# A change to a kernel

A Trainium2 kernel in Tile for eight cores. Each change is traced through the code before it is run; then its result is given, and at the end why.

## The inputs

From the reference program:

~~~python
kernel_name = 'mk_macaron_d1_jaxref_r8_b293f8'
~~~

The reference program's inputs, by name, type and shape, before any split over the cores:

~~~text
L0_attn_x: bfloat16 [2, 2048, 128]
L0_attn_rope_cos: bfloat16 [508, 4]
L0_attn_rope_sin: bfloat16 [508, 4]
L0_attn_wq: bfloat16 [128, 128]
L0_attn_wk: bfloat16 [128, 128]
L0_attn_wv: bfloat16 [128, 128]
L0_attn_wo: bfloat16 [128, 128]
L0_attn_q_norm_w: bfloat16 [8]
L0_attn_k_norm_w: bfloat16 [8]
L0_ffn_gate_w: bfloat16 [8, 128]
L0_ffn_w_gate: bfloat16 [8, 128, 176]
L0_ffn_w_up: bfloat16 [8, 128, 176]
L0_ffn_w_down: bfloat16 [8, 176, 128]
L0_ffn_sw_gate: bfloat16 [128, 176]
L0_ffn_sw_up: bfloat16 [128, 176]
L0_ffn_sw_down: bfloat16 [176, 128]
L0_ffn_shared_gate_w: bfloat16 [1, 128]
~~~

## The kernel

This version passes the check below.

~~~python
import math
import numpy as np
import ml_dtypes
import concourse.tile as tile
import concourse.bass as bass
from concourse import mybir
A = mybir.ActivationFunctionType
O = mybir.AluOpType
AX = mybir.AxisListType
BF = mybir.dt.bfloat16
F16 = mybir.dt.float16
F32 = mybir.dt.float32
I32 = mybir.dt.int32
GROUPS = [list(range(8))]
NCH = 13
SHIFT = 50.0
BG = 1.8
def input_shard_spec():
    return {}
def _selector():
    s = np.zeros((9, NCH * 128), np.float32)
    for i in range(1584):
        s[i // 176, i] = 1.0
    return s.astype(ml_dtypes.bfloat16)
def _rope_pad():
    t = np.zeros((64, 8), np.float32)
    t[:, 0:4] = 1.0
    return t.astype(ml_dtypes.bfloat16)
class Kern:
    def __init__(self, tc, ins, outs, cp, wp, pp):
        self.tc, self.nc, self.ins, self.out = tc, tc.nc, ins, outs[0]
        self.cp, self.wp, self.pp = cp, wp, pp
    def ps(self, tag, shape, dt, name):
        return self.pp.tile(shape, dt, name=name, tag=tag, bufs=3 if tag == "S" else 1)
    def identity(self):
        nc, cp = self.nc, self.cp
        ones = self.ones = cp.tile([128, 128], F32, name="ones")
        nc.gpsimd.memset(ones[:], 1.0)
        self.mhalf = cp.tile([128, 64], F32, name="mhalf")
        nc.gpsimd.memset(self.mhalf[:], -0.5)
        warm = cp.tile([128, 1], F32, name="warm")
        nc.scalar.activation(warm[:], ones[:, 0:1], A.Silu)
        self.id32 = cp.tile([128, 128], F32, name="id32")
        nc.gpsimd.affine_select(out=self.id32[:], in_=ones[:], compare_op=O.is_equal, fill=0.0, base=0,
                                pattern=[[-1, 128]], channel_multiplier=1)
        self.id16 = cp.tile([128, 128], F16, name="id16")
        nc.gpsimd.tensor_copy(self.id16[:], self.id32[:])
        self.idb = cp.tile([128, 128], BF, name="idb")
        nc.gpsimd.tensor_copy(self.idb[:], self.id32[:])
    def consts(self):
        nc, cp, ins = self.nc, self.cp, self.ins
        with self.tc.high_priority():
            self.identity()
        self.x0 = []
        warm = self.pewarm = cp.tile([128, 512], BF, name="pe_warm")
        nc.vector.memset(warm[:], 0.0)
        pw = self.ps("S", [128, 2, 512], F32, "pe_warm_out")
        for _ in range(16):
            nc.tensor.matmul(pw[:, 0, :], warm[:, 0:128], warm[:], start=True, stop=True)
        pids, pida = nc.sync.partition_id(), nc.scalar.partition_id()
        x = ins["L0_attn_x"]
        self.wg = cp.tile([128, NCH * 128], BF, name="wg")
        self.wu = cp.tile([128, NCH * 128], BF, name="wu")
        gw = self.gw = cp.tile([9, 128], BF, name="gw")
        nc.gpsimd.dma_start(out=gw[0:8, :], in_=ins["L0_ffn_gate_w"][:, :])
        nc.gpsimd.dma_start(out=gw[8:9, :], in_=ins["L0_ffn_shared_gate_w"][:, :])
        for h in range(2):
            xb = cp.tile([128, 2, 128], BF, name=f"xb{h}")
            ends = x[h].rearrange("(s q) c -> s q c", q=512)[0::3]
            nc.sync.dma_start(out=xb[:, 0, :], in_=ends[:, bass.ds(pids * 64, 64), :])
            e, pid = (nc.sync, pids) if h else (nc.scalar, pida)
            e.dma_start(out=xb[:, 1, :], in_=x[h, bass.ds(pid * 128 + 512, 128), :])
            self.x0.append(xb)
            if not h:
                for e0 in (0, 4):
                    for eng, w, n in ((nc.scalar, self.wg, "L0_ffn_w_gate"), (nc.sync, self.wu, "L0_ffn_w_up")):
                        eng.dma_start(out=w[:, 176 * e0:176 * e0 + 704].rearrange("p (e i) -> p e i", e=4), in_=ins[n][e0:e0 + 4].rearrange("e h i -> h e i"))
                nc.scalar.dma_start(out=self.wg[:, 1408:1584], in_=ins["L0_ffn_sw_gate"][:, :])
                nc.sync.dma_start(out=self.wu[:, 1408:1584], in_=ins["L0_ffn_sw_up"][:, :])
        self.sel = cp.tile([128, NCH * 128], BF, name="sel")
        nc.vector.memset(self.sel[:], 0.0)
        selt = self.nc.inline_tensor(_selector(), name="selt")
        nc.gpsimd.dma_start(out=self.sel[0:9, :], in_=selt[:, :])
        self.wd = cp.tile([128, NCH, 128], BF, name="wd")
        nc.sync.dma_start(out=self.wd[:, 0:11, :], in_=ins["L0_ffn_w_down"].rearrange("e i h -> (e i) h").rearrange("(c p) h -> p c h", p=128))
        nc.sync.dma_start(out=self.wd[:, 11, :], in_=ins["L0_ffn_sw_down"][0:128, :])
        nc.sync.dma_start(out=self.wd[0:48, 12, :], in_=ins["L0_ffn_sw_down"][128:176, :])
        wraw = self.wraw = cp.tile([128, 4, 128], BF, name="wraw")
        for i, n in enumerate(("wq", "wk", "wv", "wo")):
            nc.sync.dma_start(out=wraw[:, i, :], in_=ins["L0_attn_" + n][:, :])
        nw = cp.tile([128, 2, 8], BF, name="nw")
        for i, n in enumerate(("q_norm_w", "k_norm_w")):
            nc.gpsimd.dma_start(out=nw[:, i, :], in_=ins["L0_attn_" + n][:].unsqueeze(0).broadcast_to([128, 8]))
        dram = self.nc.dram_tensor("rope_tab", [512, 8], BF)
        padt = self.nc.inline_tensor(_rope_pad(), name="rope_pad")
        nc.gpsimd.dma_start(out=dram[0:4, :], in_=padt[0:4, :])
        nc.gpsimd.dma_start(out=dram[4:512, 0:4], in_=ins["L0_attn_rope_cos"][:, :])
        nc.gpsimd.dma_start(out=dram[4:512, 4:8], in_=ins["L0_attn_rope_sin"][:, :])
        pidg = nc.gpsimd.partition_id()
        rb = cp.tile([128, 8], BF, name="rb")
        nc.gpsimd.dma_start(out=rb[0:64, :], in_=padt[:, :])
        nc.gpsimd.dma_start(out=rb[64:128, :], in_=dram[bass.ds(pidg * 64, 64), :])
        self.cos = cp.tile([128, 8], F32, name="cos")
        self.sin = cp.tile([128, 8], F32, name="sin")
        c4 = self.cos[:].rearrange("p (d two) -> p d two", two=2)
        s4 = self.sin[:].rearrange("p (d two) -> p d two", two=2)
        for i in range(2):
            nc.gpsimd.tensor_copy(c4[:, :, i], rb[:, 0:4])
        nc.gpsimd.tensor_scalar(s4[:, :, 0], rb[:, 4:8], -1.0, None, op0=O.mult)
        nc.gpsimd.tensor_copy(s4[:, :, 1], rb[:, 4:8])
        self.wqk = cp.tile([128, 2, 16, 8], F32, name="wqk")
        nc.gpsimd.tensor_scalar(self.wqk[:, 0], nw[:, 0:1, :].broadcast_to([128, 16, 8]), 1.0 / math.sqrt(8.0), None, op0=O.mult)
        nc.gpsimd.tensor_copy(self.wqk[:, 1], nw[:, 1:2, :].broadcast_to([128, 16, 8]))
        self.wcos = cp.tile([128, 2, 16, 8], F32, name="wcos")
        self.wsin = cp.tile([128, 2, 16, 8], F32, name="wsin")
        for a in range(2):
            nc.gpsimd.tensor_tensor(self.wcos[:, a], self.wqk[:, a], self.cos[:].unsqueeze(1).broadcast_to([128, 16, 8]), op=O.mult)
            for i in range(2):
                nc.gpsimd.tensor_tensor(self.wsin[:, a, :, i::2], self.wqk[:, a, :, 1 - i::2], self.sin[:, i::2].unsqueeze(1).broadcast_to([128, 16, 4]), op=O.mult)
        self.qtok, self.ktok, self.vown, self.kall, self.vall, self.kown = [], [], [], [], [], []
        for h in range(2):
            q = cp.tile([128, 2, 4, 4, 32], F16, name=f"qtok{h}")
            k = cp.tile([128, 2, 2, 4, 32], F16, name=f"ktok{h}")
            v = cp.tile([128, 2, 16, 9], F16, name=f"vown{h}")
            nc.gpsimd.memset(q[:], 0.0)
            nc.gpsimd.memset(k[:], 0.0)
            nc.gpsimd.memset(k[:, :, :, :, 16], 1.0)
            nc.gpsimd.memset(v[:, :, :, 8], 1.0)
            self.qtok.append(q)
            self.ktok.append(k)
            self.vown.append(v)
            self.kown.append([cp.tile([128, 256], F16, name=f"kown{h}{t}") for t in range(2)])
            self.kall.append([cp.tile([128, 8, 256], F16, name=f"kall{h}{t}") for t in range(2)])
            self.vall.append(cp.tile([128, 8, 2 * 16 * 9], F16, name=f"vall{h}"))
        self.cTs = [cp.tile([128, 256], F16, name=f"cT{i}") for i in range(2)]
        self.qz = [cp.tile([128, 4, 4, 64], F16, name=f"qz{i}") for i in range(2)]
        for z in self.cTs:
            nc.vector.memset(z[:], 0.0)
        for z in self.qz:
            nc.gpsimd.memset(z[:], 0.0)
        self.nc_ = 0
        self.hold = self.tail = False
        self.gwT = None
    def prep_gate(self):
        nc, cp, gw = self.nc, self.cp, self.gw
        pt = self.ps("pv", [128, 9], BF, "pt_gw")
        nc.tensor.transpose(pt[:], gw[:], self.idb[0:9, 0:9])
        self.gwT = cp.tile([128, 9], BF, name="gwT")
        nc.vector.tensor_copy(self.gwT[:, 0:8], pt[:, 0:8])
        nc.vector.tensor_scalar(self.gwT[:, 8:9], pt[:, 8:9], 0.5, None, op0=O.mult)
    def prep_weights(self):
        nc, cp, wraw = self.nc, self.cp, self.wraw
        pw = self.ps("pv", [128, 4, 128], BF, "pt_w")
        for i in range(4):
            nc.tensor.transpose(pw[:, i, :], wraw[:, i, :], self.idb[:])
        self.wqkvo = cp.tile([128, 512], BF, name="wqkvo")
        nc.vector.tensor_copy(self.wqkvo[:], pw[:].rearrange("p a b -> p (a b)"))
    def rsqrt(self, x, scale, eps, n, pre, power=False, pool=True, fill=()):
        nc, wp = self.nc, self.wp
        v = wp.tile([128, n], F32, name=pre + "_rv", tag=f"rs_v{n}", bufs=2)
        nc.vector.tensor_scalar(v[:], x, scale, eps, op0=O.mult, op1=O.add)
        y = wp.tile([128, n], F32, name=pre + "_rs", tag=f"rs_y{n}", bufs=2)
        if power:
            nc.gpsimd.tensor_tensor(y[:], v[:], self.mhalf[:, 0:n], op=O.pow)
            return y
        sh = wp.tile([128, n], I32, name=pre + "_sh", tag=f"rs_sh{n}", bufs=2)
        nc.vector.tensor_scalar(sh[:], v[:].bitcast(I32), 1, None, op0=O.logical_shift_right)
        nc.vector.tensor_scalar(y[:].bitcast(I32), sh[:], -1.0, float(0x5F3759DF), op0=O.mult, op1=O.add)
        t = wp.tile([128, n], F32, name=pre + "_t", tag=f"rs_t{n}", bufs=2)
        if n > 2 and pool:
            g = nc.gpsimd
            for _ in range(2):
                g.tensor_tensor(t[:], y[:], y[:], op=O.mult)
                g.tensor_tensor(t[:], t[:], v[:], op=O.mult)
                g.tensor_scalar(t[:], t[:], -0.5, 1.5, op0=O.mult, op1=O.add)
                g.tensor_tensor(y[:], y[:], t[:], op=O.mult)
            return y
        fill = iter(fill)
        for _ in range(2):
            nc.vector.tensor_tensor(t[:], y[:], y[:], op=O.mult)
            next(fill, int)()
            nc.vector.scalar_tensor_tensor(t[:], v[:], -0.5, t[:], op0=O.mult, op1=O.mult)
            next(fill, int)()
            nc.vector.scalar_tensor_tensor(y[:], t[:], 1.5, y[:], op0=O.add, op1=O.mult)
            next(fill, int)()
        return y
    def ln_steps(self, x, pre, split, res):
        nc, wp = self.nc, self.wp
        g = nc.gpsimd
        st = wp.tile([128, 2, 6], F32, name=pre + "_st", tag="ln_st", bufs=2)
        mv = wp.tile([128, 2, 2], F32, name=pre + "_mv", tag="ln_mv", bufs=2)
        for j in range(2):
            nc.vector.bn_stats(st[:, j, :], x[:, j, :])
        yield 0.3
        for j in range(2):
            nc.vector.bn_aggr(mv[:, j, :], st[:, j, :])
        rs = self.rsqrt(mv[:, :, 1], 1.0, 1e-5, 2, pre, True)
        yield 0.3, 0.8
        hi = wp.tile([128, 2, 128], F16, name=pre + "_hi", tag="ln_hi", bufs=2)
        if not split:
            for j in range(2):
                nc.vector.tensor_scalar(hi[:, j, :], x[:, j, :], mv[:, j, 0:1], rs[:, j:j + 1], op0=O.subtract, op1=O.mult)
            res.append((hi, None))
            yield 0.4, 0.4
            return
        xn = wp.tile([128, 2, 128], F32, name=pre + "_xn", tag="ln_xn", bufs=2)
        for j in range(2):
            nc.vector.tensor_scalar(xn[:, j, :], x[:, j, :], mv[:, j, 0:1], rs[:, j:j + 1], op0=O.subtract, op1=O.mult)
        yield 0.4
        nc.vector.tensor_copy(hi[:], xn[:])
        lo = wp.tile([128, 2, 128], F16, name=pre + "_lo", tag="ln_lo", bufs=2)
        g.tensor_tensor(lo[:], xn[:], hi[:], op=O.subtract)
        res.append((hi, lo))
        yield 0.3, 0.8
    def gating(self, lg, pre, bg, tag="m"):
        nc, wp = self.nc, self.wp
        e = nc.gpsimd if bg else nc.vector
        t8 = wp.tile([128, 2, 8], F32, name=pre + "_t8", tag="f_t8", bufs=2)
        for j in range(2):
            nc.vector.max(t8[:, j, :], lg[:, j, 0:8])
        yield 0.2
        nb = wp.tile([128, 2], F32, name=pre + "_nb", tag="f_nb", bufs=2)
        e.tensor_tensor(nb[:], t8[:, :, 0], t8[:, :, 1], op=O.add)
        e.tensor_scalar(nb[:], nb[:], -0.5, None, op0=O.mult)
        e.memset(t8[:, :, 2:8], 3.0e38)
        yield 0.3, 0.8
        rp = wp.tile([128, 2, 8], F32, name=pre + "_rp", tag="f_rp", bufs=2)
        for j in range(2):
            nc.vector.match_replace(rp[:, j, :], t8[:, j, :], lg[:, j, 0:8], -3.0e38)
        mk = wp.tile([128, 2, 9], F32, name=pre + "_mk", tag="f_mk", bufs=2)
        e.memset(mk[:], 1.0)
        nc.vector.tensor_tensor(mk[:, :, 0:8], rp[:], lg[:, :, 0:8], op=O.not_equal)
        th = wp.tile([128, 2, 9], F32, name=pre + "_th", tag="f_th", bufs=2)
        for j in range(2):
            nc.scalar.activation(th[:, j, 0:8], lg[:, j, 0:8], A.Tanh, bias=nb[:, j:j + 1], scale=1.0)
        nc.scalar.activation(th[:, :, 8], lg[:, :, 8], A.Tanh)
        yield 0.4, 1.0
        c = wp.tile([128, 2, 9], F16, name=pre + "_c", tag="f_c", bufs=2)
        nc.vector.scalar_tensor_tensor(c[:], th[:], 1.0, mk[:], op0=O.add, op1=O.mult)
        yield 0.2, 0.4
        pc = self.ps(tag, [9, 256], F16, pre + "_pc")
        for j in range(2):
            nc.tensor.transpose(pc[:, j * 128:(j + 1) * 128], c[:, j, :], self.id16[:])
        self.cT = self.cTs[self.nc_ % 2]
        self.nc_ += 1
        nc.vector.tensor_copy(self.cT[0:9, :], pc[:])
        yield 0.6
    def spread(self, cT, pre):
        nc = self.nc
        d = nc.dram_tensor(pre + "_cd", [9, 256], F16)
        nc.sync.dma_start(out=d[:, :], in_=cT[0:9, :])
        cb = self.cp.tile([128, NCH, 256], F16, name=pre + "_cb")
        for e in range(9):
            a, end = 176 * e, 176 * e + 176
            while a < end:
                n = min(end, (a // 128 + 1) * 128) - a
                nc.sync.dma_start(out=cb[a % 128:a % 128 + n, a // 128, :], in_=d[e:e + 1, :].broadcast_to([n, 256]))
                a += n
        return cb
    def ffn_bg(self, x, y, pre):
        bg = True
        nc, wp = self.nc, self.wp
        res = []
        yield from self.ln_steps(x, pre, True, res)
        hi, lo = res[0]
        pt = self.ps("m", [128, 4, 128], F16, pre + "_pt")
        for j in range(2):
            nc.tensor.transpose(pt[:, j, :], hi[:, j, :], self.id16[:])
        xT = wp.tile([128, 4, 128], F16, name=pre + "_xT", tag="f_xT", bufs=2)
        for j in range(2):
            nc.tensor.transpose(pt[:, 2 + j, :], lo[:, j, :], self.id16[:])
        nc.vector.tensor_copy(xT[:], pt[:])
        xhT = xT[:, 0:2, :].rearrange("p a b -> p (a b)")
        yield 0.6, 0.3
        pl = self.ps("m", [128, 2, 16], F32, pre + "_pl")
        for j in range(2):
            nc.tensor.matmul(pl[:, j, 0:9], xT[:, j, :], self.gwT[:], start=True, stop=False)
            nc.tensor.matmul(pl[:, j, 0:9], xT[:, 2 + j, :], self.gwT[:], start=False, stop=True)
        lg = wp.tile([128, 2, 9], F32, name=pre + "_lg", tag="f_lg", bufs=2)
        nc.vector.tensor_copy(lg[:], pl[:, :, 0:9])
        yield 0.6, 0.2
        yield from self.gating(lg, pre, bg)
        cT = self.cT
        hh = wp.tile([128, NCH, 256], F16, name=pre + "_h", tag="f_h", bufs=2)
        cb = self.spread(cT, pre)
        for c0 in range(0, NCH, 2):
            n = min(2, NCH - c0)
            rows = 128 if n == 2 else 48
            def mm(w, rhs, name):
                if self.tail:
                    p = self.ps("S", [128, 2, 512], F32, f"{pre}_{name}{c0}")[:, 0, :]
                    for i in range(n):
                        cc = c0 + i
                        nc.tensor.matmul(p[0:rows, i * 256:(i + 1) * 256], w[:, cc * 128:cc * 128 + rows], rhs, start=True, stop=True)
                    return p[0:rows, 0:n * 256]
                p = self.ps("m", [128, 512], F32, f"{pre}_{name}{c0}")
                self.cols += 512
                for i in range(n):
                    cc = c0 + i
                    nc.tensor.matmul(p[0:rows, i * 256:(i + 1) * 256], w[:, cc * 128:cc * 128 + rows], rhs, start=True, stop=True)
                return p[0:rows, 0:n * 256]
            def tl(name):
                return wp.tile([128, 512], F16, name=f"{pre}_{name}{c0}", tag="f_" + name, bufs=2)[0:rows, 0:n * 256]
            hv = hh[0:rows, c0:c0 + n, :].rearrange("p a b -> p (a b)")
            sg = tl("sgb")
            G = mm(self.wg, xhT, "g")
            if self.tail:
                nc.scalar.activation(sg, G, A.Silu)
                yield 0
                U = mm(self.wu, xhT, "u")
                nc.vector.tensor_tensor(hv, U, sg, op=O.mult)
                yield 0
                continue
            th = tl("th")
            def act(th=th, sg=sg, G=G):
                nc.scalar.activation(th, G, A.Tanh, scale=0.5)
                nc.vector.scalar_tensor_tensor(sg, th, 1.0, G, op0=O.add, op1=O.mult)
            self.deferred.append(act)
            yield 9.0, 1.0
            U = mm(self.wu, xhT, "u")
            nc.vector.scalar_tensor_tensor(hv, U, 0.5, sg, op0=O.mult, op1=O.mult)
            yield 9.0
        for c0 in range(0, NCH, 4):
            m = min(4, NCH - c0)
            rows = 128 if m == 4 else 48
            hv = hh[0:rows, c0:c0 + m, :]
            nc.vector.tensor_tensor(hv, hv, cb[0:rows, c0:c0 + m, :], op=O.mult)
            yield 0.3
        po = self.ps("pv" if self.tail else "m", [128, 2, 128], F32, pre + "_po")
        self.hold = True
        for j in range(2):
            for cc in range(NCH):
                rows = 128 if cc < 12 else 48
                nc.tensor.matmul(po[:, j, :], hh[0:rows, cc, j * 128:(j + 1) * 128], self.wd[0:rows, cc, :], start=(cc == 0), stop=(cc == NCH - 1))
                self.cols += 128
                if cc in (4, 8, 12) and (cc, j) != (12, 1):
                    yield 0.9
        nc.vector.scalar_tensor_tensor(y, po[:], 0.25, x[:], op0=O.mult, op1=O.add)
        self.hold = False
        yield 0.4
    def ffn_fg(self, x, y, pre, power=True, late=False, tail=False):
        nc, wp, V = self.nc, self.wp, self.nc.vector
        st = wp.tile([128, 2, 6], F32, name=pre + "_st", tag="ln_st", bufs=2)
        mv = wp.tile([128, 2, 2], F32, name=pre + "_mv", tag="ln_mv", bufs=2)
        for j in range(2):
            V.bn_stats(st[:, j, :], x[:, j, :])
        for j in range(2):
            V.bn_aggr(mv[:, j, :], st[:, j, :])
        rs = self.rsqrt(mv[:, :, 1], 1.0, 1e-5, 2, pre, power)
        yield
        if self.gwT is None:
            self.prep_gate()
        hi = wp.tile([128, 2, 128], F16, name=pre + "_hi", tag="ln_hi", bufs=2)
        for j in range(2):
            V.tensor_scalar(hi[:, j, :], x[:, j, :], mv[:, j, 0:1], rs[:, j:j + 1], op0=O.subtract, op1=O.mult)
        yield
        pt = self.ps("S" if late else "m", [128, 4, 128], F16, pre + "_pt")
        xT = wp.tile([128, 4, 128], F16, name=pre + "_xT", tag="f_xT", bufs=2)
        for j in range(2):
            nc.tensor.transpose(pt[:, j, :], hi[:, j, :], self.id16[:])
        V.tensor_copy(xT[:, 0:2], pt[:, 0:2])
        xhT = xT[:, 0:2, :].rearrange("p a b -> p (a b)")
        hh = wp.tile([128, NCH, 256], F16, name=pre + "_h", tag="f_h", bufs=2)
        G, S, C, U = {}, {}, {}, {}
        pool = range(7) if late else (2, 4) if tail else ()
        copied = range(7) if late else (1, 2, 3, 4)
        def span(p):
            n = 2 if p < 6 else 1
            return 2 * p, n, 128 if n == 2 else 48
        def issue(p):
            c0, n, rows = span(p)
            gu = G[p] = self.ps("S", [128, 2, 512], F32, f"{pre}_gu{p}")
            for a, w in ((0, self.wg), (1, self.wu)):
                for i in range(n):
                    cc = c0 + i
                    nc.tensor.matmul(gu[0:rows, a, i * 256:(i + 1) * 256], w[:, cc * 128:cc * 128 + rows], xhT, start=True, stop=True)
            S[p] = wp.tile([128, 512], F16, name=f"{pre}_sg{p}", tag="f_sgl" if late else "f_sg", bufs=7)
            nc.scalar.activation(S[p][0:rows, 0:n * 256], gu[0:rows, 0, 0:n * 256], A.Silu)
            U[p] = gu[0:rows, 1, 0:n * 256]
            if p in copied:
                U[p] = wp.tile([128, 512], F16, name=f"{pre}_su{p}", tag="f_su", bufs=7)[0:rows, 0:n * 256]
                nc.scalar.copy(U[p], gu[0:rows, 1, 0:n * 256])
        def mult(p):
            c0, n, rows = span(p)
            hv = hh[0:rows, c0:c0 + n, :].rearrange("p a b -> p (a b)")
            e = nc.gpsimd if p in pool else V
            e.tensor_tensor(hv, U[p], S[p][0:rows, 0:n * 256], op=O.mult)
        def spread(c0, copy=True):
            m = min(4, NCH - c0)
            rows = 128 if m == 4 else 48
            CB = self.ps("S", [128, 2, 512], F32, f"{pre}_cb{c0}")
            cv = CB[:].rearrange("p a b -> p (a b)")
            for i in range(m):
                cc = c0 + i
                nc.tensor.matmul(cv[0:rows, i * 256:(i + 1) * 256], self.sel[:, cc * 128:cc * 128 + rows], self.cT[:], start=True, stop=True)
            C[c0] = cv[0:rows, 0:m * 256]
            if copy:
                cs = wp.tile([128, 4, 256], F16, name=f"{pre}_cs{c0}", tag="f_cs", bufs=2)
                C[c0] = cs[0:rows, 0:m].rearrange("p a b -> p (a b)")
                nc.scalar.copy(C[c0], cv[0:rows, 0:m * 256])
        def weigh(c0):
            m = min(4, NCH - c0)
            rows = 128 if m == 4 else 48
            hv = hh[0:rows, c0:c0 + m, :].rearrange("p a b -> p (a b)")
            V.tensor_tensor(hv, hv, C[c0], op=O.mult)
        def down(c0):
            for j in range(2):
                for cc in range(c0, min(c0 + 4, NCH)):
                    rows = 128 if cc < 12 else 48
                    nc.tensor.matmul(po[j][:, 0:128], hh[0:rows, cc, j * 128:(j + 1) * 128], self.wd[0:rows, cc, :], start=(cc == 0), stop=(cc == 11))
        def low():
            xn = wp.tile([128, 2, 128], F32, name=pre + "_xn", tag="ln_xn", bufs=2)
            for j in range(2):
                V.tensor_scalar(xn[:, j, :], x[:, j, :], mv[:, j, 0:1], rs[:, j:j + 1], op0=O.subtract, op1=O.mult)
            lo = wp.tile([128, 2, 128], F16, name=pre + "_lo", tag="ln_lo", bufs=2)
            V.tensor_tensor(lo[:], xn[:], hi[:], op=O.subtract)
            return lo
        def rest():
            lo = low()
            yield
            pt = self.ps("m", [128, 4, 128], F16, pre + "_pt2")
            for j in range(2):
                nc.tensor.transpose(pt[:, 2 + j, :], lo[:, j, :], self.id16[:])
            V.tensor_copy(xT[:, 2:4], pt[:, 2:4])
            yield 0.6, 0.3
            pl = self.ps("m", [128, 2, 16], F32, pre + "_pl")
            for j in range(2):
                nc.tensor.matmul(pl[:, j, 0:9], xT[:, j, :], self.gwT[:], start=True, stop=False)
                nc.tensor.matmul(pl[:, j, 0:9], xT[:, 2 + j, :], self.gwT[:], start=False, stop=True)
            lg = wp.tile([128, 2, 9], F32, name=pre + "_lg", tag="f_lg", bufs=2)
            V.tensor_copy(lg[:], pl[:, :, 0:9])
            yield 0.6, 0.2
            yield from self.gating(lg, pre, True)
            C["cb"] = self.spread(self.cT, pre)
            yield 0.1, 8.0
        def rest2():
            cb = C["cb"]
            for c0 in range(0, NCH, 4):
                m = min(4, NCH - c0)
                rows = 128 if m == 4 else 48
                hv = hh[0:rows, c0:c0 + m, :]
                V.tensor_tensor(hv, hv, cb[0:rows, c0:c0 + m, :], op=O.mult)
                yield 0.2
            po = self.ps("m", [128, 2, 128], F32, pre + "_po")
            self.hold = True
            for j in range(2):
                for cc in range(NCH):
                    rows = 128 if cc < 12 else 48
                    nc.tensor.matmul(po[:, j, :], hh[0:rows, cc, j * 128:(j + 1) * 128], self.wd[0:rows, cc, :], start=(cc == 0), stop=(cc == NCH - 1))
                    self.cols += 128
                    if cc in (4, 8, 12) and (cc, j) != (12, 1):
                        yield 0.9
            V.scalar_tensor_tensor(y[:], po[:], 0.25, x[:], op0=O.mult, op1=O.add)
            self.hold = False
            yield 0.4, 0.3
        yield
        if late:
            self.rest, self.rest2 = rest, rest2
            for p in range(7):
                issue(p)
                mult(p)
                yield
            return
        pw = self.ps("pv", [128, 512], F32, pre + "_warm")
        def warm(n):
            for _ in range(n):
                nc.tensor.matmul(pw[:, 0:256], self.pewarm[:, 0:128], self.pewarm[:, 0:256], start=True, stop=True)
        issue(0)
        issue(1)
        lo = low()
        for j in range(2):
            nc.tensor.transpose(pt[:, 2 + j, :], lo[:, j, :], self.id16[:])
        issue(2)
        V.tensor_copy(xT[:, 2:4], pt[:, 2:4])
        mult(0)
        pl = self.ps("m", [128, 2, 16], F32, pre + "_pl")
        for j in range(2):
            nc.tensor.matmul(pl[:, j, 0:9], xT[:, j, :], self.gwT[:], start=True, stop=False)
            nc.tensor.matmul(pl[:, j, 0:9], xT[:, 2 + j, :], self.gwT[:], start=False, stop=True)
        lg = wp.tile([128, 2, 9], F32, name=pre + "_lg", tag="f_lg", bufs=2)
        warm(3)
        issue(3)
        V.tensor_copy(lg[:], pl[:, :, 0:9])
        yield
        g = self.gating(lg, pre, False)
        next(g)
        next(g)
        next(g)
        mult(1)
        warm(3)
        issue(4)
        mult(2)
        warm(3)
        issue(5)
        yield
        next(g)
        mult(3)
        run(g)
        warm(3)
        issue(6)
        mult(4)
        warm(3)
        po = [self.ps(t, [128, 512], F32, f"{pre}_po{t}") for t in ("m", "pv")]
        spread(0, False)
        mult(5)
        spread(4)
        mult(6)
        yield
        spread(8)
        weigh(0)
        down(0)
        spread(12, False)
        weigh(4)
        weigh(12)
        down(4)
        down(12)
        yield
        weigh(8)
        down(8)
        for j in range(2):
            V.scalar_tensor_tensor(y[:, j], po[j][:, 0:128], 0.25, x[:, j, :], op0=O.mult, op1=O.add)
        yield
    def qkv(self, x, h, bg):
        nc, wp, e = self.nc, self.wp, self.nc.vector
        pre = f"a{h}"
        if bg:
            res = []
            yield from self.ln_steps(x, pre, False, res)
            hi = res[0][0]
        else:
            st = wp.tile([128, 2, 6], F32, name=pre + "_st", tag="ln_st", bufs=2)
            mv = wp.tile([128, 2, 2], F32, name=pre + "_mv", tag="ln_mv", bufs=2)
            for j in range(2):
                e.bn_stats(st[:, j, :], x[:, j, :])
            for j in range(2):
                e.bn_aggr(mv[:, j, :], st[:, j, :])
            rs = self.rsqrt(mv[:, :, 1], 1.0, 1e-5, 2, pre, True)
            yield
            hi = wp.tile([128, 2, 128], F16, name=pre + "_hi", tag="ln_hi", bufs=2)
            for j in range(2):
                e.tensor_scalar(hi[:, j, :], x[:, j, :], mv[:, j, 0:1], rs[:, j:j + 1], op0=O.subtract, op1=O.mult)
        pt = self.ps("m", [128, 2, 128], F16, pre + "_pt")
        for j in range(2):
            nc.tensor.transpose(pt[:, j, :], hi[:, j, :], self.id16[:])
        xT = wp.tile([128, 2, 128], F16, name=pre + "_xT", tag="a_xT", bufs=2)
        nc.vector.tensor_copy(xT[:], pt[:])
        yield 0.6, 0.3
        raw = wp.tile([128, 2, 384], F32, name=pre + "_raw", tag="a_raw", bufs=1)
        sq = wp.tile([128, 2, 256], F32, name=pre + "_sq", tag="a_sq", bufs=1)
        if bg:
            for j in range(2):
                p = self.ps("m", [128, 512], F32, f"{pre}_qkv{j}")
                nc.tensor.matmul(p[:, 0:384], xT[:, j, :], self.wqkvo[:, 0:384], start=True, stop=True)
                nc.vector.tensor_copy(raw[:, j], p[:, 0:384])
                yield 0.8
            nc.gpsimd.tensor_copy(self.vown[h][:, :, :, 0:8], raw[:, :, 256:384].rearrange("p j (h d) -> p j h d", d=8))
            nc.vector.tensor_tensor(sq[:], raw[:, :, 0:256], raw[:, :, 0:256], op=O.mult)
            yield 0.4
        else:
            ps = [self.ps("m", [128, 512], F32, pre + "_qkv0"), self.ps("pv", [128, 512], F32, pre + "_qkv1")]
            for j in range(2):
                nc.tensor.matmul(ps[j][:, 0:384], xT[:, j, :], self.wqkvo[:, 0:384], start=True, stop=True)
        ph = "p (h d) -> p h d"
        def roped(a):
            src = [(raw[:, j] if bg or not a else ps[j][:])[:, 128 * a:128 * a + 128].rearrange(ph, d=8) for j in range(2)]
            pr = wp.tile([128, 2, 16, 8], F32, name=f"{pre}{a}_pr", tag="a_pr", bufs=4)
            t1 = wp.tile([128, 16, 8], F32, name=f"{pre}{a}_t1", tag="a_t1", bufs=2)
            t2 = wp.tile([128, 16, 8], F32, name=f"{pre}{a}_t2", tag="a_t2", bufs=2)
            ops = [(t1[:], src[0], self.wcos[:, a], O.mult)]
            ops += [(t2[:, :, i::2], src[0][:, :, 1 - i::2], self.wsin[:, a, :, i::2], O.mult) for i in range(2)]
            ops += [(pr[:, 1], src[1], self.wqk[:, a], O.mult), (pr[:, 0], t1[:], t2[:], O.add)]
            return pr, [lambda o=o, x=x, y=y, op=op: e.tensor_tensor(o, x, y, op=op) for o, x, y, op in ops]
        kr, kops = roped(1)
        if not bg:
            for j in range(2):
                nc.scalar.activation(sq[:, j, :], ps[j][:, 0:256], A.Square)
                for f in (kops[0:3], kops[3:4])[j]:
                    f()
            for j in range(2):
                nc.scalar.copy(raw[:, j, 0:128], ps[j][:, 0:128])
            for j in range(2):
                nc.scalar.copy(self.vown[h][:, j, :, 0:8], ps[j][:, 256:384].rearrange("p (h d) -> p h d", d=8))
            kops[4]()
            yield
        ss = wp.tile([128, 2, 2, 16], F32, name=pre + "_ss", tag="a_ss", bufs=2)
        for a in range(2):
            nc.vector.tensor_reduce(ss[:, a], sq[:, :, 128 * a:128 * a + 128].rearrange("p j (h d) -> p j h d", d=8), axis=AX.X, op=O.add)
        qr, qops = roped(0)
        rs = self.rsqrt(ss[:].rearrange("p a j h -> p (a j h)"), 0.125, 1e-6, 64, pre, False, bg, () if bg else qops)
        rs = rs[:].rearrange("p (a j h) -> p a j h", a=2, j=2)
        if not bg:
            yield
        if bg:
            yield 0.6
            for f in kops:
                f()
            yield 0.6
            for f in qops:
                f()
            yield 0.6, 2.0
        for j in range(2):
            o = self.ktok[h][:, j].rearrange("p t g c -> p (t g) c")[:, :, 0:16].rearrange("p a (s d) -> p a s d", s=2)
            e.tensor_tensor(o, kr[:, j].rearrange("p (a s) d -> p a s d", s=2), rs[:, 1, j].rearrange("p (a s) -> p a s", s=2).unsqueeze(3).broadcast_to([128, 8, 2, 8]), op=O.mult)
        if bg:
            yield 0.4, 0.5
            pk = self.ps("m", [128, 2, 256], F16, pre + "_pk")
            pk = [pk[:, t] for t in range(2)]
        else:
            pk = [self.ps(tag, [128, 256], F16, f"{pre}_pk{tag}")[:] for tag in ("m", "pv")]
        for t in range(2):
            for j in range(2):
                nc.tensor.transpose(pk[t][:, j * 128:(j + 1) * 128], self.ktok[h][:, j, t].rearrange("p g c -> p (g c)"), self.id16[:])
        for t in range(2):
            nc.vector.tensor_copy(self.kown[h][t][:], pk[t])
        self.exchange(h)
        yield 0.8
        for hg in range(4):
            t, s = divmod(hg, 2)
            sl = slice(8 * s, 8 * s + 8)
            v = qr[:].rearrange("p j (t g s) d -> p j t g s d", t=2, g=4)[:, :, t, :, s, :]
            e.tensor_tensor(self.qtok[h][:, :, hg, :, sl], v, rs[:, 0].rearrange("p j (t g s) -> p j t g s", t=2, g=4)[:, :, t, :, s].unsqueeze(3).broadcast_to([128, 2, 4, 8]), op=O.mult)
            if not hg and not bg:
                yield
        yield 0.6, 0.3
    def qT(self, h, hg, name, pool, tag):
        nc = self.nc
        pq = self.ps("m", [128, 256], F16, f"{name}_pq")
        for j in range(2):
            nc.tensor.transpose(pq[:, j * 128:(j + 1) * 128], self.qtok[h][:, j, hg].rearrange("p g c -> p (g c)"), self.id16[:])
        t = pool.tile([128, 256], F16, name=name, tag=tag, bufs=8)
        nc.vector.tensor_copy(t[:], pq[:])
        return t
    def exchange(self, h):
        ka, ko, va, vo = self.kall[h], self.kown[h], self.vall[h], self.vown[h]
        with self.tc.collective(replica_groups=GROUPS, shared_outs=[ka[0][:], va[:], ka[1][:]], sems=3) as cc:
            parts = [(ka[0][:], ko[0][:]), (va[:], vo[:].rearrange("p j h d -> p (j h d)")), (ka[1][:], ko[1][:])]
            n = [cc.remote_dma_broadcast_einops(o, i, remote_sem=s, repeat="R p f -> S p R f") for s, (o, i) in zip(cc.sems, parts)]
            for s, (o, _), c in zip(cc.sems, parts, n):
                cc.wait_inc(s, c, acquire=[o])
    def max_hg(self, h, hg):
        nc = self.nc
        t = hg // 2
        first = not (h or hg)
        qz = self.qz[self.nz % 2]
        self.nz += 1
        if first:
            q0 = self.ps("m", [128, 256], F16, f"q0{h}{hg}_pq")
            for j in range(2):
                nc.tensor.transpose(q0[:, j * 128:(j + 1) * 128], self.qtok[h][:, j, hg].rearrange("p g c -> p (g c)"), self.id16[:])
        else:
            q0 = self.qT(h, hg, f"q0{h}{hg}", self.wp, "q0")
        for g in range(4):
            sl = slice(32 * g, 32 * g + 32)
            cp = nc.vector.tensor_copy if first else nc.gpsimd.tensor_copy
            cp(qz[sl, :, g, :], q0[sl, :].rearrange("p (k c) -> p k c", k=4))
        yield 0.6, 1.4
        m8 = self.wp.tile([128, 4, 2], F32, name=f"m8{h}{hg}", tag="m8", bufs=3)
        blk = lambda k, p: qz[:, k, 2 * p:2 * p + 2, :].rearrange("p a b -> p (a b)")
        ks = self.kall[h][t][:, 0, 64:128]
        if first:
            pm = [self.ps("S", [128, 2, 512], F32, f"pm{h}{hg}{p}")[:, 0, :] for p in range(2)]
            for p in range(2):
                nc.tensor.matmul(pm[p], blk(1, p), self.kall[h][t][:, :, 64:128], start=True, stop=True)
            pn = self.ps("S", [128, 2, 512], F32, f"pn{h}{hg}")[:, 0, 0:384].rearrange("p (a b) -> p a b", a=6)
        else:
            for p in range(2):
                pm = self.ps("m", [128, 512], F32, f"pm{h}{hg}{p}")
                self.cols += 512
                nc.tensor.matmul(pm[:], blk(1, p), self.kall[h][t][:, :, 64:128], start=True, stop=True)
                nc.vector.reduce_max(m8[:, 0, p:p + 1], pm[:], axis=AX.X)
                yield 0.9
            pn = self.ps("m", [128, 6, 64], F32, f"pn{h}{hg}")[:]
        for i, k in enumerate((3, 0, 2)):
            for p in range(2):
                nc.tensor.matmul(pn[:, 2 * i + p, :], blk(k, p), ks, start=True, stop=True)
        for p in range(2 if first else 0):
            nc.vector.reduce_max(m8[:, 0, p:p + 1], pm[p], axis=AX.X)
        nc.vector.tensor_reduce(m8[:, 1:4].rearrange("p a b -> p (a b)"), pn, axis=AX.X, op=O.max)
        e = nc.vector if first else nc.gpsimd
        q = self.qtok[h]
        for u in range(2):
            for half in range(2):
                e.tensor_scalar(q[64 * half:64 * half + 64, :, hg, u::2, 16], m8[64 * u:64 * u + 64, 2 - 2 * half:4 - 2 * half, :],
                                -1.0, -SHIFT, op0=O.mult, op1=O.add)
        if not first:
            yield 0.9, 1.0
        self.qt[h, hg] = self.qT(h, hg, f"qT{h}{hg}", self.wp, "qT")
        yield 0.6, 0.3
    def finish_hg(self, h, hg):
        nc, wp = self.nc, self.wp
        t, s = divmod(hg, 2)
        ot = wp.tile([128, 256], F32, name=f"ot{h}{hg}", tag="t_ot", bufs=2)
        nc.vector.tensor_copy(ot[:], self.pv)
        yield 0.35
        pot = self.ps("m", [128, 2, 4, 32], F32, f"pot{h}{hg}")
        for j in range(2):
            nc.tensor.transpose(pot[:, j].rearrange("p g c -> p (g c)"), ot[:, j * 128:(j + 1) * 128], self.id32[:])
        rl = self.rl[:, h, hg]
        nc.vector.reciprocal(rl, pot[:, :, :, 8])
        nc.vector.tensor_tensor(self.at[h][:, :, t, :, s, :], pot[:, :, :, 0:8], rl.unsqueeze(3).broadcast_to([128, 2, 4, 8]), op=O.mult)
        yield 0.5
    def project(self, h):
        nc, wp = self.nc, self.wp
        pa = self.ps("m", [128, 2, 128], F16, f"pa{h}")
        for j in range(2):
            nc.tensor.transpose(pa[:, j, :], self.at[h][:, j].rearrange("p t g s d -> p (t g s d)"), self.id16[:])
        aT = wp.tile([128, 2, 128], F16, name=f"aT{h}", tag="t_aT", bufs=2)
        nc.vector.tensor_copy(aT[:], pa[:])
        yield 0.6, 0.4
        pw = self.ps("m", [128, 2, 128], F32, f"pw{h}")
        for j in range(2):
            nc.tensor.matmul(pw[:, j, :], aT[:, j, :], self.wqkvo[:, 384:512], start=True, stop=True)
        nc.vector.tensor_tensor(self.x2[h][:], pw[:], self.x1[h][:], op=O.add)
        yield 0.6, 0.4
    def scores(self, h, hg, r):
        nc = self.nc
        t = hg // 2
        qT = self.qt[h, hg]
        S = [self.ps("S", [128, 2, 512], F32, f"S{h}{hg}{r}{sp}") for sp in range(2)]
        for j in range(2):
            for g in range(4):
                nc.tensor.matmul(S[g // 2][:, g % 2, j * 256:(j + 1) * 256], self.kall[h][t][32 * g:32 * g + 32, r, j * 128:(j + 1) * 128],
                                 qT[32 * g:32 * g + 32, :], start=True, stop=True, tile_position=(32 * g, 0))
        return S
    def exps(self, h, hg, r, S):
        P = []
        for sp in range(2):
            p = self.wp.tile([128, 2, 512], BF, name=f"P{h}{hg}{r}{sp}", tag="P", bufs=6)
            self.nc.scalar.activation(p[:], S[sp][:], A.Exp)
            P.append(p)
            if not sp:
                self.flush()
        return P
    def busy(self):
        self.nc.tensor.matmul(self.pvb[:, 256:512], self.pewarm[:, 0:128], self.pewarm[:, 0:256], start=False, stop=False, skip_group_check=True)
        self.cols += 256
    def flush(self):
        for f in self.deferred:
            f()
        self.deferred.clear()
    def step(self, bg, force=False):
        self.flush()
        self.force = force
        return next(bg, 9.0)
    def values(self, h, hg, r, P):
        t, s = divmod(hg, 2)
        v = self.vall[h][:, r, :].rearrange("p (j h d) -> p j h d", j=2, d=9)
        for j in range(2):
            for g in range(4):
                self.nc.tensor.matmul(self.pv[32 * g:32 * g + 9, :], v[:, j, 8 * t + 2 * g + s, :], P[g // 2][:, g % 2, j * 256:(j + 1) * 256],
                                      start=(r == 0 and j == 0), stop=(r == 7 and j == 1), tile_position=(0, 32 * g))
    def attention(self, bg):
        seq = [(h, hg, r) for h in range(2) for hg in range(4) for r in range(8)]
        S = self.scores(*seq[0])
        prev = fin = None
        for i, (h, hg, r) in enumerate(seq):
            self.now = i
            self.urgent = seq[min(i + 5, len(seq) - 1)][0:2] not in self.qt
            left = BG
            late = bool(self.deferred)
            P = self.exps(h, hg, r, S)
            if i + 1 < len(seq):
                n = seq[i + 1]
                while (n[0], n[1]) not in self.qt:
                    self.step(bg, True)
                S = self.scores(*n)
            if fin:
                run(fin)
                self.finished.add(done)
                left -= 0.9
                fin = None
            elif not late:
                left -= self.step(bg)
            if prev is not None:
                self.values(*prev)
                if prev[2] == 7:
                    while self.hold:
                        self.step(bg, True)
                    done = prev[0:2]
                    fin = self.finish_hg(*done)
                    next(fin)
            prev = (h, hg, r, P)
            self.now = i + 0.5
            while left >= 0.6:
                left -= self.step(bg)
            while self.cols < 768:
                self.busy()
            self.cols = 0
        self.values(*prev)
        self.flush()
        while self.hold:
            self.step(bg, True)
        self.force = True
    def attention_exact(self, h):
        nc, wp = self.nc, self.wp
        for hg in range(4):
            nc.vector.memset(self.qtok[h][:, :, hg, :, 16], 0.0)
            q0 = self.qT(h, hg, f"qX{h}{hg}", wp, "q0")
            em = wp.tile([128, 2, 2, 4], F32, name=f"em{h}{hg}", tag="em", bufs=2)
            for g in range(4):
                for j in range(2):
                    for p in range(2):
                        pm = self.ps("S", [128, 2, 512], F32, f"em{h}{hg}{g}{j}{p}")
                        for i in range(2):
                            r0 = 4 * p + 2 * i
                            nc.tensor.matmul(pm[:, i, :], q0[32 * g:32 * g + 32, 128 * j:128 * j + 128],
                                             self.kall[h][hg // 2][32 * g:32 * g + 32, r0:r0 + 2, :], start=True, stop=True, tile_position=(32 * g, 0))
                        nc.vector.reduce_max(em[:, p, j, g:g + 1], pm[:].rearrange("p a b -> p (a b)"), axis=AX.X)
            nc.vector.tensor_tensor(em[:, 0], em[:, 0], em[:, 1], op=O.max)
            nc.vector.tensor_scalar(self.qtok[h][:, :, hg, :, 16], em[:, 0], -1.0, None, op0=O.mult)
            self.qt[h, hg] = self.qT(h, hg, f"qE{h}{hg}", self.wp, "qT")
            for r in range(8):
                self.values(h, hg, r, self.exps(h, hg, r, self.scores(h, hg, r)))
            for _ in self.finish_hg(h, hg):
                pass
    def check(self):
        nc, cp = self.nc, self.cp
        rl = self.rl[:].rearrange("p a b c d -> p (a b c d)")
        ok = cp.tile([128, 64], F32, name="ok")
        nc.vector.tensor_scalar(ok[:], rl, 1.0e-36, None, op0=O.is_ge)
        nc.vector.scalar_tensor_tensor(ok[:], rl, 1.0e25, ok[:], op0=O.is_le, op1=O.mult)
        cnt = cp.tile([128, 1], F32, name="okc")
        nc.vector.reduce_sum(cnt[:], ok[:], axis=AX.X)
        all_ = cp.tile([128, 8], F32, name="okall")
        with self.tc.collective(replica_groups=GROUPS, shared_outs=[all_[:]], sems=1) as cc:
            (s,) = cc.sems
            n = cc.remote_dma_broadcast_einops(all_[:].rearrange("p (r f) -> p r f", r=8), cnt[:], remote_sem=s, repeat="R p f -> S p R f")
            cc.wait_inc(s, n, acquire=[all_[:]])
        yield
        tot = cp.tile([128, 1], F32, name="oktot")
        nc.vector.reduce_sum(tot[:], all_[:], axis=AX.X)
        pc = self.ps("m", [1, 1], F32, "okp")[:]
        nc.tensor.matmul(pc, tot[:], self.ones[:, 0:1], start=True, stop=True)
        self.bad = cp.tile([1, 1], I32, name="bad")
        nc.vector.tensor_scalar(self.bad[:], pc, -1.0, 65536.0, op0=O.mult, op1=O.add)
        yield
    def warm(self, n):
        for _ in range(n):
            self.nc.tensor.matmul(self.pw[:, 0, 0:256], self.pewarm[:, 0:128], self.pewarm[:, 0:256], start=True, stop=True)
    def chain(self, *gens):
        for g in gens:
            yield from g
    def output(self, h, name=""):
        nc = self.nc
        ya = self.cp.tile([128, 8, 256], BF, name=f"yall{h}{name}")
        with self.tc.collective(replica_groups=GROUPS, shared_outs=[ya[:]], sems=1) as cc:
            (s,) = cc.sems
            n = cc.remote_dma_broadcast_einops(ya[:], self.y[:, h].rearrange("p j c -> p (j c)"), remote_sem=s, repeat="R p f -> S p R f")
            cc.wait_inc(s, n, acquire=[ya[:]])
        yv = ya[:].rearrange("p r (j c) -> p r j c", j=2)
        o = self.out[h]
        e = (nc.sync, nc.scalar, nc.gpsimd) if h else (nc.sync, nc.sync, nc.sync)
        e[0].dma_start(out=o[512:1536].rearrange("(r p) c -> p r c", p=128), in_=yv[:, :, 1, :])
        e[1].dma_start(out=o[0:512].rearrange("(r p) c -> p r c", p=64), in_=yv[0:64, :, 0, :])
        e[2].dma_start(out=o[1536:2048].rearrange("(r p) c -> p r c", p=64), in_=yv[64:128, :, 0, :])
def run(g):
    for _ in g:
        pass
def kernel(tc, ins, outs):
    with tc.sbuf_pool(name="cp", bufs=1) as cp, tc.sbuf_pool(name="wp", bufs=2) as wp, tc.psum_pool(name="pp", bufs=1) as pp:
        k = Kern(tc, ins, outs, cp, wp, pp)
        k.qt, k.nz, k.finished, k.deferred, k.now, k.force, k.cols, k.urgent = {}, 0, set(), [], 0, False, 0, False
        k.at = [cp.tile([128, 2, 2, 4, 2, 8], F16, name=f"at{h}") for h in range(2)]
        k.x1 = [cp.tile([128, 2, 128], F32, name=f"x1{h}") for h in range(2)]
        k.x2 = [cp.tile([128, 2, 128], F32, name=f"x2{h}") for h in range(2)]
        k.y = cp.tile([128, 2, 2, 128], BF, name="yb")
        k.rl = cp.tile([128, 2, 4, 2, 4], F32, name="rl")
        k.consts()
        E = mybir.EngineType
        def merge(*gens):
            gens, ready, main, last = list(gens), {g: 0.0 for g in gens}, gens[0], None
            while gens:
                if k.hold:
                    g = last
                else:
                    able = [g for g in gens if k.force or ready[g] <= k.now]
                    if not able:
                        yield 9.0
                        continue
                    g = main if k.urgent and main in able else able[0]
                c = next(g, None)
                last = g
                gens.remove(g)
                if c is None:
                    continue
                gens.append(g)
                c, d = c if isinstance(c, tuple) else (c, 0.0)
                ready[g] = k.now + d
                yield c
        def batch1(rest):
            yield from rest
            yield from k.rest2()
            yield from k.qkv(k.x1[1], 1, True)
        def maxes(h, hgs):
            for hg in hgs:
                yield from k.max_hg(h, hg)
        def batch0():
            while (0, 3) not in k.finished:
                yield 0.0, 0.5
            yield from k.project(0)
            yield from k.ffn_bg(k.x2[0], k.y[:, 0], "f20")
            k.output(0)
            yield 0.1
        def work(rest):
            yield from merge(maxes(0, (1, 2, 3)), batch1(rest))
            yield from merge(maxes(1, range(4)), batch0())
        def adv(g, n=1):
            for _ in range(n):
                next(g, None)
        nc = tc.nc
        with tc.manual_schedule(engines={E.PE, E.Activation, E.DVE}):
            run(k.ffn_fg(k.x0[0], k.x1[0], "f10", False))
            qa = k.qkv(k.x1[0], 0, False)
            fb = k.ffn_fg(k.x0[1], k.x1[1], "f11", True, True)
            adv(qa)
            k.prep_weights()
            for g, n in ((fb, 1), (qa, 1), (fb, 1), (qa, 1), (fb, 1), (qa, 1), (fb, 5), (qa, 1), (fb, 2)):
                adv(g, n)
            adv(qa)
            gm = k.max_hg(0, 0)
            adv(gm)
            ex = wp.tile([128, 1], F32, name="exp_set")
            nc.scalar.activation(ex[:], k.id32[:, 0:1], A.Exp)
            run(qa)
            run(fb)
            rest = k.rest()
            k.pw = k.ps("pv", [128, 2, 256], F32, "pe_warm_head")
            k.warm(16)
            run(gm)
            adv(rest)
            k.pvb = k.ps("pv", [128, 512], F32, "pv")
            nc.vector.memset(k.pvb[:], 0.0)
            k.pv = k.pvb[:, 0:256]
            bg = work(rest)
            k.attention(bg)
            k.tail = True
            k.pw = k.ps("S", [128, 2, 512], F32, "pe_warm_tail")
            k.warm(4)
            fin, pr = k.finish_hg(1, 3), k.project(1)
            ft = k.ffn_fg(k.x2[1], k.y[:, 1], "f21", tail=True)
            ck = k.check()
            for g, n in ((fin, 4), (fin, 4), (pr, 3), (pr, 6), (ft, 0), (ck, 12), (ft, 0)):
                adv(g)
                k.warm(n)
            run(bg)
            adv(ft)
            adv(ft)
            adv(ft)
            adv(ck)
            run(ft)
        bad = nc.values_load(k.bad[0:1, 0:1], min_val=0, max_val=65536)
        with tc.If(bad != 0):
            for h in range(2):
                k.pv = k.ps("pv", [128, 256], F32, f"pvx{h}")[:]
                nc.vector.memset(k.pv, 0.0)
                k.attention_exact(h)
                run(k.project(h))
                run(k.ffn_fg(k.x2[h], k.y[:, h], f"g2{h}"))
            k.output(0, "x")
        k.output(1)
~~~

## The check

Each version is built for the chip and then run in the instruction-level simulator with its race detector on. The run must end, and the outputs must be finite and agree with the reference within bounds. A version can fail by a data race, a semaphore race, a deadlock, NaN or inf, wrong values, a read of memory that it has not written, or a refusal by the build. The simulator fills memory that was never written with NaN and refuses most reads of bytes that still belong to an earlier tile. Tile gives a tile its slot at its first write; tiles of one tag take their slots in the order in which the code first writes them, while other ready work may be reordered; a deadlock over slots is found when the kernel is built.

## Change 1, to the kernel above

~~~diff
--- before.py
+++ after.py
@@ -479,23 +479,23 @@
             nc.tensor.matmul(pl[:, j, 0:9], xT[:, 2 + j, :], self.gwT[:], start=False, stop=True)
         lg = wp.tile([128, 2, 9], F32, name=pre + "_lg", tag="f_lg", bufs=2)
         warm(3)
-        issue(3)
         V.tensor_copy(lg[:], pl[:, :, 0:9])
-        yield
         g = self.gating(lg, pre, False)
         next(g)
         next(g)
         next(g)
+        issue(3)
+        yield
         mult(1)
         warm(3)
         issue(4)
+        next(g)
         mult(2)
+        run(g)
         warm(3)
         issue(5)
-        yield
-        next(g)
         mult(3)
-        run(g)
+        yield
         warm(3)
         issue(6)
         mult(4)
@@ -831,6 +831,7 @@
         nc.vector.reduce_sum(tot[:], all_[:], axis=AX.X)
         pc = self.ps("m", [1, 1], F32, "okp")[:]
         nc.tensor.matmul(pc, tot[:], self.ones[:, 0:1], start=True, stop=True)
+        yield
         self.bad = cp.tile([1, 1], I32, name="bad")
         nc.vector.tensor_scalar(self.bad[:], pc, -1.0, 65536.0, op0=O.mult, op1=O.add)
         yield
@@ -945,6 +946,7 @@
             run(bg)
             adv(ft)
             adv(ft)
+            adv(ck)
             adv(ft)
             adv(ck)
             run(ft)
~~~

### Trace

1. The hunks.
   - Hunk 1, non-late body of `ffn_fg`: `issue(3)` (an "S" tile of 3 slots, a Silu, a copy) and the fourth `yield` move behind the three `next(g)`. The fourth `next(g)` moves between `issue(4)` and `mult(2)`. `run(g)` moves before `issue(5)`, and the fifth `yield` moves behind `mult(3)`. `run(g)` writes the [9,256] F16 tile `_pc`, tag "m", and then `cT`.
   - Hunk 2, `check`: a new `yield` between the matmul into `okp` (tag "m") and the `tensor_scalar` that reads it into `bad`.
   - Hunk 3, tail: one `adv(ck)` more, between the second and third `adv(ft)` after `run(bg)`.

2. "S" slots after the move. `issue(0)`, `issue(1)` and `issue(2)` fill the three slots. `issue(3)` needs one of them back, such as gu0. Its readers are Silu(0) and `mult(0)`, since 0 is not in `copied`; `mult(0)` is written before it. `issue(4)` can take the slot of gu1, read only by the Silu and `nc.scalar.copy`. `issue(5)` can take that of gu2 and `issue(6)` that of gu3, both copied. `spread(0, False)` takes gu4's slot, also copied. `spread(4)` takes gu5's, and `mult(5)` stands just before it. No cycle among S slots.

3. Does the ACT order block? The Tanh of `gating` now precedes Silu(3) and needs `nb`, which comes from DVE's `tensor_tensor` and `tensor_scalar` on `t8`, from `lg`, from `pl`. None needs `issue(3)`. In the fourth segment `c` needs `th`, already ahead in ACT order. That closes for f10, where no `check` runs alongside.

4. Where does `ft` stand in the tail? The loop gives it two advances: the first ends at the yield after `rsqrt`, the second after `hi`. `ck` has one, ending after its collective. After `run(bg)`, the first `adv(ft)` transposes into `pt` (tag "m") and ends before `if late`. The second runs `issue(0)` through `issue(3)`, with `pl` copied into `lg` and three segments of `gating` done. Tag "m" is then idle: `pt` was last read by `V.tensor_copy(xT[:, 2:4], ...)`, and `pl` by the copy into `lg`.

5. The new `adv(ck)` now runs `pc = self.ps("m", [1, 1], F32, "okp")` and its matmul, then stops at the new `yield`. `okp` holds tag "m", for which `ps` gives `bufs=3 if tag == "S" else 1`, so one slot. Its reader, `nc.vector.tensor_scalar(self.bad[:], pc, ...)`, is not yet written.

6. The third `adv(ft)` resumes at `mult(1)`, runs `issue(4)`, `next(g)` (gives `c`), `mult(2)` and `run(g)`. The last goes to `pc = self.ps(tag, [9, 256], F16, pre + "_pc")` with default `tag="m"`, two transposes on PE, and `nc.vector.tensor_copy(self.cT[0:9, :], pc[:])` on DVE. It then continues through `issue(5)` and `mult(3)` to the yield. Only the following `adv(ck)` writes the reader of `okp`.

7. Can the transposes get a slot? The release of `okp` depends on all its accessors, including the `tensor_scalar` into `bad`. That instruction is on DVE, behind the `cT` copy in code order. The tail is under `manual_schedule(engines={E.PE, E.Activation, E.DVE})`, which keeps PE and DVE in the written order. The chain is:
   - transposes into `f21_pc` wait for the slot of `okp`;
   - the slot waits for the DVE `tensor_scalar` into `bad`;
   - that is queued behind the DVE copy of `f21_pc` into `cT`;
   - the copy waits for the transposes.
   
   This is a closed cycle. Could `_pc` take another slot? It is first written after `okp`, and tag "m" has one slot, so no.

8. Did the earlier order have it? There, matmul and `tensor_scalar` of `ck` were one segment, run whole before `run(g)`, so `okp` was finished before `_pc`. The new `yield`, the early `adv(ck)` and the moved `run(g)` make the cycle together.

9. Remaining places. `run(ft)` still follows the last `adv(ck)`, and `values_load` of `bad` stands after both, so `bad` has a writer. `cT` is written before `spread(0, False)`. The calls inside the `If` use `run`, without `ck`, and close as in steps 2 and 3. No operand changes engine or memory.

10. The one fault is the slot cycle on tag "m" in the tail. It does not depend on timing, since both DVE and PE orders are fixed, and it is met at the build, before any value can be wrong or stale. Forecast: a deadlock over the single "m" slot between `okp` and `f21_pc`.

Verdict before the run: it deadlocks (chance of passing: 3 in 100).

### Result

The version deadlocked.

~~~text
concourse.bass_interp.DeadlockException: Deadlock detected!
Tile f21_pc_3030 (needed by I-3031, InstMatmult from kernel.py::243) is waiting for a slot of tag 'm' of pool 'pp' (bufs=1); all of that tag's slots are held by okp_3012.
If the tiles on a line above must be live at the same time, raise bufs= for their tag or give some of them another tag.
Core 0, ins I-3032, InstMatmult from kernel.py::243 deadlocked waiting for instruction I-3031, InstMatmult from kernel.py::243 to start in instruction I-3032
Core 0, ins I-3033, InstTensorCopy from kernel.py::246 deadlocked waiting for instruction I-3031, InstMatmult from kernel.py::243 to complete in instruction I-3033
Core 0, ins I-3033, InstTensorCopy from kernel.py::246 deadlocked waiting for instruction I-3032, InstMatmult from kernel.py::243 to complete in instruction I-3033
Core 0, ins I-3034, InstMatmult from kernel.py::467 deadlocked waiting for instruction I-3032, InstMatmult from kernel.py::243 to start in instruction I-3034
Core 0, ins I-3035, InstMatmult from kernel.py::467 deadlocked waiting for instruction I-3034, InstMatmult from kernel.py::467 to start in instruction I-3035
Core 0, ins I-3036, InstMatmult from kernel.py::467 deadlocked waiting for instruction I-3035, InstMatmult from kernel.py::467 to start in instruction I-3036
Core 0, ins I-3038, InstMatmult from kernel.py::376 deadlocked waiting for instruction I-3036, InstMatmult from kernel.py::467 to start in instruction I-3038
Core 0, ins I-3039, InstMatmult from kernel.py::376 deadlocked waiting for instruction I-3038, InstMatmult from kernel.py::376 to start in instruction I-3039
Core 0, ins I-3040, InstMatmult from kernel.py::376 deadlocked waiting for instruction I-3038, InstMatmult from kernel.py::376 to start in instruction I-3040
Core 0, ins I-3040, InstMatmult from kernel.py::376 deadlocked waiting for instruction I-3039, InstMatmult from /opt
~~~

## Trying a fix

Step 7 found it: `f21_pc_3030`, needed by I-3031, waits for the one "m" slot held by `okp_3012`, and the `cT` copy I-3033 stands before the unnamed reader into `bad`. Tag "S" keeps both advances; "pv" would not serve, since `f21_warm` spans them.

~~~diff
--- before.py
+++ after.py
@@ -830,5 +830,5 @@
         tot = cp.tile([128, 1], F32, name="oktot")
         nc.vector.reduce_sum(tot[:], all_[:], axis=AX.X)
-        pc = self.ps("m", [1, 1], F32, "okp")[:]
+        pc = self.ps("S", [1, 1], F32, "okp")[:]
         nc.tensor.matmul(pc, tot[:], self.ones[:, 0:1], start=True, stop=True)
         yield
~~~

`f21_pc` no longer meets `okp` on "m". In "S", `okp` can take the slot of gu1, whose Silu and copy are written. `issue(4)` and `issue(5)` can use those of gu2 and gu3, both copied. The reader into `bad` precedes `issue(6)`, so three slots suffice, and the later spreads follow `mult(5)` and `mult(6)`. PSUM totals stay. The remaining risk is a second fault in the moved `gating` segments that the build error hid; it looks small. Chance of passing: 92 in 100.

The patched version passed the check.

The patch cures the fault for the check: the run bears out that `okp` on "m" closed the cycle and that three "S" slots suffice. It does not show the exact slot rotation, and the patched version was not run on a chip. All three hunks stay; the price is one "S" slot held by `okp` until its reader is done. Putting the new `yield` of `check` behind the `tensor_scalar` would be another place to mend.

## Why change 1 failed

The deciding rule is that a one-slot tag is not given out again until its holder's last access; it comes from the message and from `bufs=3 if tag == "S" else 1`. Before the change, the matmul into `okp` and its reader stood in one segment of `check`, so no segment of `ft` could come between them and ask for tag "m".

On a chip. The build stops while the instructions are being ordered, so no program exists and nothing reaches a chip.

The trace in hindsight. Step 7 decided it, and it holds. Steps 4 to 6, which count the advances, hold as well: `ft` is parked after `issue(3)` when `okp` is written, and `run(g)` comes in the next advance.

The result confirms step 7's claim that `_pc` finds no other slot. Step 2's finding of no cycle among the "S" slots and step 9's remarks are not contradicted by the patched version, which keeps the moved `issue(3)` and `run(g)`, the new `yield` in `check` and the extra `adv(ck)`. With `okp` in "S" the slots pass on in a different rotation from the one in step 2.

To carry over. When a `yield` is put between the write and the last read of a tile on a one-slot tag, list what the other interleaved generators write under that tag before the reader is reached, with the fixed engine order in mind. A tag with more slots can close the same cycle once all of its slots are held by tiles whose last accesses stand behind the waiting write.
